# A change to a kernel

A Trainium2 kernel in raw Bass. Each change is traced through the code before it is run; then its result is given, and at the end why.

## The inputs

From the reference program:

~~~python
kernel_name = 'mk_adaln_ffn_d4_seqx_r4_9a1552'
~~~

The reference program's inputs, by name, type and shape:

~~~text
x: float32 [4, 512, 512]
fside_BxSxS_0: float32 [4, 512, 512]
cond_512: float32 [4, 128]
L0_cond_w: float32 [512]
L0_cond_u: float32 [512]
L0_ffn_w_router: float32 [512, 16]
L0_ffn_we1: float32 [16, 512, 256]
L0_ffn_we3: float32 [16, 512, 256]
L0_ffn_we2: float32 [16, 256, 512]
L0_ffn_ws1: float32 [512, 1024]
L0_ffn_ws3: float32 [512, 1024]
L0_ffn_ws2: float32 [1024, 512]
L1_cond_w: float32 [512]
L1_cond_u: float32 [512]
L1_ffn_w_router: float32 [512, 128]
L1_ffn_w_gate: float32 [512, 2048]
L1_ffn_w_up: float32 [512, 2048]
L1_ffn_w_down: float32 [256, 512]
L1_ffn_amplitudes: float32 [128, 8, 2]
L1_ffn_expert_scale: float32 [128]
L1_ffn_shared_w_gate: float32 [512, 512]
L1_ffn_shared_w_up: float32 [512, 512]
L1_ffn_shared_w_down: float32 [512, 512]
L2_cond_w: float32 [512]
L2_cond_u: float32 [512]
L2_ffn_w1: float32 [2048, 512]
L2_ffn_b1: float32 [2048]
L2_ffn_w2: float32 [512, 2048]
L2_ffn_b2: float32 [512]
L3_cond_w: float32 [512]
L3_cond_u: float32 [512]
L3_ffn_w_gate: float32 [2048, 512]
L3_ffn_w_up: float32 [2048, 512]
L3_ffn_w_down: float32 [512, 2048]
~~~

## The kernel

This version passes the check below. Parts that the changes do not touch are left out, as marked.

~~~python
import concourse.bass as bass
from concourse import mybir
F32 = mybir.dt.float32
F32R = mybir.dt.float32r
BF16 = mybir.dt.bfloat16
FP8 = mybir.dt.float8e4
U32 = mybir.dt.uint32
ALU = mybir.AluOpType
ACT = mybir.ActivationFunctionType
AX = mybir.AxisListType
RADD = bass.bass_isa.ReduceOp.add
P = 128
D = 512
C = D // P
NB = 4
S = 512
T = NB * S
Q = S // P
E0, K0 = 16, 4
E1, KB, K1 = 128, 8, 4
HU = 256
F = 2048
SHARED0 = 1024 // HU
SHARED1 = 512 // HU
BLOCK = 32
MAGIC = 12582912.0
# ... lines 27 to 29 left out
def at_least(engine, sem, value):
    if not (isinstance(value, int) and value <= 0):
        engine.wait_ge(sem, value)
def alone(engine, passed):
    engine.nop().then_inc(passed, 1)
def adaln_ffn_kernel(nc, A, out):
# ... lines 36 to 46 left out
    def sem(name):
        return nc.alloc_semaphore(name)
# ... lines 49 to 51 left out
    ratios = dram("ratios", [3, C * NB, P, S], F32)
# ... lines 53 to 59 left out
    XT = sb("XT", [P, C, T], F32)
# ... lines 61 to 68 left out
    wmean = sb("wmean", [P, 2], F32)
    both = place[0]
    Z = [sb("Zh", [P, C, T], F32R), sb("Zl", [P, C, T], F32R)]
# ... lines 72 to 78 left out
    sg = [sb(f"sg{m}", [P, S], F32) for m in range(2)]
# ... lines 80 to 89 left out
    uk = sb("uk", [P, S], F32)
    ek = sb("ek", [P, S], F32)
    ekv = sb("ekv", [P, S], F32)
    euk = sb("euk", [P, S], F32)
    eukv = sb("eukv", [P, S], F32)
    nf = sb("nf", [P, S], F32)
# ... lines 96 to 101 stand in the diff
        n = 4
        for k in shape[1:]:
            n *= k
# ... lines 105 to 123 left out
    mx = ax("mx", [P, Q])
# ... lines 125 to 146 left out
    tq = sb("tq", [P, D], F32)
    qz = sb("qz", [P, D], BF16)
# ... lines 149 to 170 left out
    bank = [nc.alloc_psum_tensor(f"bank{i}", [P, 512], F32) for i in range(8)]
# ... lines 172 to 193 left out
    s_nd = sem("s_nd")
    s_dd = sem("s_dd")
    s_rat = sem("s_rat")
    s_rst = [sem("s_rst0"), sem("s_rst1")]
    s_rld = [sem("s_rld0"), sem("s_rld1")]
# ... lines 199 to 204 stand in the diff
    s_wlo = sem("s_wlo")
    s_h = sem("s_h")
    s_silu = sem("s_silu")
# ... lines 208 to 211 left out
    s_gl = sem("s_gl")
    s_o = sem("s_o")
    s_x = sem("s_x")
# ... lines 215 to 246 left out
    s_t1 = sem("s_t1")
# ... lines 248 to 255 left out
    s_qz = sem("s_qz")
    s_xk = sem("s_xk")
    s_t3 = sem("s_t3")
# ... lines 259 to 290 left out
    N0 = 4 * (SHARED0 + E0)
    U1 = SHARED0 + E0
# ... lines 293 to 298 left out
    def w_parts(pool):
        w1, w3, w2 = pool
        a = w1.rearrange("(c p) h -> p c h", p=P)
        b = w3.rearrange("(c p) h -> p c h", p=P)
        parts = [[(slice(0, HU), a[:, 2 * r:2 * r + 2, :]), (slice(HU, 2 * HU), b[:, 2 * r:2 * r + 2, :])]
                 for r in range(2)]
        if w2 is not None:
            w = w2.rearrange("(m p) d -> p m d", p=P)
            parts.append([(0, w[:, 0:1, :]), (1, w[:, 1:2, :])])
        return parts
    def shared0_pool(u):
        return (A["L0_ffn_ws1"][:, u * HU:(u + 1) * HU], A["L0_ffn_ws3"][:, u * HU:(u + 1) * HU],
                A["L0_ffn_ws2"][u * HU:(u + 1) * HU, :])
    def shared1_pool(u):
        return (A["L1_ffn_shared_w_gate"][:, u * HU:(u + 1) * HU], A["L1_ffn_shared_w_up"][:, u * HU:(u + 1) * HU],
                A["L1_ffn_shared_w_down"][u * HU:(u + 1) * HU, :])
    w_rows = {
        "gate": A["L3_ffn_w_gate"], "up": A["L3_ffn_w_up"],
        "down": A["L3_ffn_w_down"].rearrange("o (q f) -> (o q) f", f=D),
# ... lines 318 to 326 stand in the diff
    LAYS = {0: 0, 1: 1, 2: 2, 4: 3, 5: 4, 6: 5}
    MXD = 10
    ALONG2 = [("w1", s) if s < 4 else ("w2", s - 4) for s in range(8)]
    def loops(engine, n):
        return engine.Fori(0, n)
    bz_t, bx, bh, bg, bu, bo, bq = bank[0], bank[1], bank[2:4], bank[4], bank[5], bank[6], bank[7]
    NT = T // P
# ... lines 334 to 338 left out
    def passes(engine, body):
        def stages(t):
            return "".join(s for s, lag in zip("ABCDE", (-1, 0, 1, 2, 3)) if 0 <= t - lag < NT)
# ... lines 342 to 355 left out
    def tail_sp(sp):
        sp.wait_ge(s_x, ALLX)
# ... lines 358 to 362 left out
        with nc.allow_non_contiguous_dma("a bias, once"):
            sp.dma_start(b2c[:, :], A["L2_ffn_b2"].rearrange("(c p) -> p c", p=P)).then_inc(s_tb, 16)
        load_ratio(1, r2[0], 0, s_r2[0])
        load_ratio(1, r2[1], 1, s_r2[1])
        sp.dma_start(b1b[:, :], A["L2_ffn_b1"].rearrange("(o f) -> o f", o=1).to_broadcast([P, F])).then_inc(s_tb, 16)
# ... lines 368 to 373 left out
        for t in range(NT + 3):
# ... lines 375 to 380 left out
            if t >= 3:
                e = t - 3
                sp.wait_ge(s_yo, e + 1)
                sp.dma_start(out[e // Q, (e % Q) * P:(e % Q + 1) * P, :].rearrange("p (c k) -> p c k", k=P),
                             XT[:, :, e * P:(e + 1) * P]).then_inc(s_out, 16)
        sp.wait_ge(s_out, 16 * NT)
    def tail_dve(v):
        v.wait_ge(s_x, ALLX)
        v.memset(magic[:, :], MAGIC).then_inc(s_mg, 1)
        def body(t, slot, stages):
            a, i, c, d, e = t + 1, t, t - 1, t - 2, t - 3
            sa, sb2 = stA[1 - slot], stA[slot]
            counts = {}
            def own(name, sem_, per, tile, ins):
                counts[name] = counts.get(name, 0) + 1
                ins.then_inc(sem_, 1)
                v.wait_ge(sem_, per * tile + counts[name])
# ... lines 398 to 412 stand in the diff
            if "B" in stages:
                for k in range(HC):
                    v.wait_ge(s_hp, HC * i + k + 1)
                    hk = hh[:, k * D:(k + 1) * D]
                    v.scalar_tensor_tensor(hk, bh[k % 2][:, :], sb2[:, 4:5], b1b[:, k * D:(k + 1) * D], ALU.mult, ALU.add).then_inc(s_hv, 1)
                    if k:
                        gelu_max(k - 1)
                gelu_max(HC - 1)
                v.wait_ge(s_hm, HC * i + HC)
                own_b(v.tensor_reduce(stB[:, 5:6], stB[:, 8:8 + HC], AX.X, ALU.max))
# ... lines 423 to 428 stand in the diff
                at_least(v, s_mzi, c)
                v.tensor_tensor(z3[:, :], sgk[:, :], bx[:, :], ALU.mult).then_inc(s_z3, 1)
                v.wait_ge(s_z3, c + 1)
                own_c(v.tensor_reduce(bz[0][:, :], blk(z3[:, :]), AX.X, ALU.max, apply_absolute_value=True))
                own_c(v.tensor_scalar(bz[1][:, :].bitcast(U32), bz[0][:, :].bitcast(U32), EXPONENT, None, ALU.bitwise_and))
                at_least(v, s_mz, c)
                own_c(v.tensor_scalar(bz[2][:, :], bz[1][:, :], TINY, 16.0, ALU.max, ALU.mult))
                v.reciprocal(bz[3][:, :], bz[2][:, :]).then_inc(s_bz, 1)
            if "E" in stages:
                v.wait_ge(s_op3, e + 1)
                v.tensor_tensor(tile_x(e), chan(bo), tile_x(e), ALU.add).then_inc(s_yo, 1)
            for k in range(HC):
                if "D" in stages:
                    if k == 0:
                        at_least(v, s_i8, 2 * d)
# ... lines 444 to 450 left out
                if "B" in stages and k < 2:
# ... lines 452 to 454 left out
                    v.tensor_scalar(qh[:, part], hh[:, part], MAGIC, 127.0, ALU.subtract, ALU.min).then_inc(s_qh, 1)
                if "D" in stages and k % 2:
                    part, blocks = slice(k // 2 * HH, (k // 2 + 1) * HH), slice(k // 2 * NI // 2, (k // 2 + 1) * NI // 2)
                    v.wait_ge(s_gv, HC * d + k + 1)
                    v.tensor_reduce(bi[0][:, blocks], blk(it[:, part]), AX.X, ALU.max, apply_absolute_value=True).then_inc(s_m3, 1)
            if "D" in stages:
# ... lines 461 to 466 left out
                v.reciprocal(bi[3][:, :], bi[2][:, :]).then_inc(s_m3, 1)
# ... lines 468 to 482 left out
            if "B" in stages:
                v.wait_ge(s_op2, i + 1)
                v.scalar_tensor_tensor(tile_x(i), chan(bo), stB[:, 7:8], tile_x(i), ALU.mult, ALU.add).then_inc(s_x2, 1)
        passes(v, body)
    def tail_act(act):
        act.wait_ge(s_x, ALLX)
        act.wait_ge(s_mg, 1)
        act.wait_ge(s_tb, 32)
        def begin(n):
            at_least(act, s_t1, n)
            at_least(act, s_t2, n)
            alone(act, s_passed["act"])
            act.activation(z2T[:, :, :], tile_x(n), ACT.Sigmoid).then_inc(s_sg2, 1)
            for c4 in range(C):
                last = act.activation(xcol[:, c4, :], XT[:, c4, bass.ds(n * P, P)], ACT.Identity, bias=b2c[:, c4:c4 + 1])
            last.then_inc(s_xc, 1)
        def body(t, slot, stages):
            a, i, c, d, e = t + 1, t, t - 1, t - 2, t - 3
            if isinstance(t, int) and t == -1:
                begin(0)
            if "C" in stages:
                act.wait_ge(s_x2, c + 1)
                at_least(act, s_z3, c)
# ... lines 506 to 511 stand in the diff
            for k in range(HC):
                if "B" in stages:
                    act.wait_ge(s_hv, HC * i + k + 1)
                    hk = hh[:, k * D:(k + 1) * D]
                    act.activation(hk, hk, ACT.Gelu).then_inc(s_ge, 1)
                if "E" in stages and k in (1, 3):
                    u = k // 2
                    act.wait_ge(s_t8, 2 * e + u + 1)
                    act.activation(ibT[:, u * HT:(u + 1) * HT, :].rearrange("p c t -> p (c t)"), bf(bq), ACT.Copy).then_inc(s_e8, 1)
            for k in range(HC):
                if "D" in stages:
                    act.wait_ge(s_gp, HC * d + k + 1)
                    at_least(act, s_gv, HC * d + k - 1)
                    act.activation(sl[k % 2][:, :], bg[:, :], ACT.Silu).then_inc(s_sl3, 1)
                if "B" in stages and k < 2:
                    part = slice(k * HH, (k + 1) * HH)
# ... lines 528 to 535 stand in the diff
                act.wait_ge(s_t6, c + 1)
                act.activation(mzT[:, :, :].rearrange("p c t -> p (c t)"), bf(bz_t)[:, 0:D], ACT.Copy).then_inc(s_e6, 1)
            if "B" in stages:
                for u in range(2):
                    act.wait_ge(s_t4, 2 * i + u + 1)
                    act.activation(qhT[:, u * HT:(u + 1) * HT, :].rearrange("p c t -> p (c t)"), bf((bq, bz_t)[u]), ACT.Copy).then_inc(s_e4, 1)
        passes(act, body)
    def tail_pool(g):
        g.wait_ge(s_x, ALLX)
        half = slice(NI // 2, NI)
        def ratio_mult(n, slot):
            g.wait_ge(s_sg2, n + 1)
            g.wait_ge(s_r2[slot], 8 * (n - slot) + 16)
            g.tensor_tensor(z2T[:, :, :], z2T[:, :, :], r2[slot][:, :, :], ALU.mult).then_inc(s_z2, 1)
        def body(t, slot, stages):
# ... lines 551 to 556 stand in the diff
                g.tensor_tensor(blk(mzi[:, :]), blk(z3[:, :]), wide_blk(bz[3][:, :], NZ), ALU.mult).then_inc(s_mzi, 1)
                g.wait_ge(s_mz8, c + 1)
# ... lines 559 to 566 stand in the diff
                g.wait_ge(s_i8, 2 * d + 2)
                at_least(g, s_t8, 2 * d)
                alone(g, s_passed["pool"])
                g.tensor_tensor(blk(ib[:, HH:F]), blk(i8[:, HH:F]), wide_blk(bi[2][:, half], NI // 2), ALU.mult).then_inc(s_ibg, 1)
        passes(g, body)
    def tail_pe(pe):
        pe.wait_ge(s_x, ALLX)
# ... lines 574 to 577 left out
        def body(t, slot, stages):
            a, i, c, d, e = t + 1, t, t - 1, t - 2, t - 3
            if "A" in stages:
                pe.wait_ge(s_z2, a + 1)
                turn(lambda k: z2T[:, k, :], C, bz_t, ident, s_t1)
                pe.wait_ge(s_xc, a + 1)
                at_least(pe, s_z3, c)
                turn(lambda k: xcol[:, k, :], C, bx, ident, s_t2)
            for k in range(HC):
                if "B" in stages:
                    if k == 0:
                        pe.wait_ge(s_e3, i + 1)
                        pe.wait_ge(s_wT, 16)
                    at_least(pe, s_hv, HC * i + k - 1)
# ... lines 592 to 601 left out
                if "C" in stages and k == 1:
                    if "A" in stages:
                        pe.wait_ge(s_xk, a + 1)
                    else:
                        pe.wait_ge(s_z3, c)
                    pe.wait_ge(s_r3[1 - slot], 8 * (c - (1 - slot)) + 16)
                    turn(lambda n: r3[1 - slot][:, n, :], C, bx, ident, s_t5)
            if "E" in stages:
                pe.wait_ge(s_wT, 16 * 5)
                pe.wait_ge(s_x2, min(t, NT) if isinstance(t, int) else t)
# ... lines 612 to 628 left out
            if "A" in stages:
                pe.wait_ge(s_qz, a + 1)
# ... lines 631 to 654 left out
    def _(sp):
        vec = lambda name: A[name].rearrange("(c p) -> p c", p=P)
        with nc.allow_non_contiguous_dma("channel tables, once"):
            sp.dma_start(condb[:, :], A["cond_512"].rearrange("(o b) k -> o (b k)", o=1).to_broadcast([P, NB * P])).then_inc(s_small, 16)
# ... lines 659 to 661 left out
        def portion(parts, r, q, slot):
            at_least(sp, s_wlo, q - 1)
            if not isinstance(q, int):
                alone(sp, s_passed["sp"])
            for where, src in parts[r]:
                dst = raw[slot][:, where:where + 1, :] if isinstance(where, int) else raw[slot][:, :, where]
                sp.dma_start(dst, src).then_inc(s_raw[slot], 16)
        def unit(pool, q0, slot0, n=3):
            parts = w_parts(pool)
            for r in range(n):
                portion(parts, r, q0 + r, (slot0 + r) % 2)
# ... lines 673 to 689 left out
        sp.wait_ge(s_rat, NB * C)
        sp.wait_ge(s_z, NB * C)
        sp.wait_ge(s_fst[0], 16 * 8)
        sp.wait_ge(s_fst[1], 16 * 8)
        sp.dma_start(rw_raw[:, :, 0:E0], A["L0_ffn_w_router"].rearrange("(c p) e -> p c e", p=P)).then_inc(s_rwl, 16)
# ... lines 695 to 698 left out
        for b in range(NB):
            sp.wait_ge(s_rev[2], b + 1)
            for q in range(Q):
                sp.dma_start(cw_rows[:, b * S + q * P:b * S + (q + 1) * P], cwT[32 * q:32 * q + E0, 0:P]).then_inc(s_cst, 16)
# ... lines 703 to 705 left out
        def along(j, s8):
            first = sum(len(ALONG[s]) for s in range(s8))
# ... lines 708 to 719 left out
        def cw_load(rows, row, tt, n, slot):
# ... lines 721 to 723 left out
            sp.dma_start(cwb[slot][:, :], src).then_inc(s_cwb[slot], 16)
# ... lines 725 to 730 left out
        def expert_pair(j, last):
            for s8 in range(8):
                if s8 in (0, 4):
                    a = s8 // 4
                    at_least(sp, s_gm, 13 + 6 * j + 3 * a)
                    sp.dma_start(kt[a][:, :], ft[bass.ds(2 * j + a, 1)].rearrange("o p f -> (o p) f")).then_inc(s_kt[a], 16)
                nj, par, tt = j + (s8 + 1) // 8, (s8 + 1) % 8 // 4, (s8 + 1) % 4
                if tt < 3 and not (last and s8 == 7):
                    pool = shared1_pool(0) if last and par == 1 else expert_pool(2 * nj + par + 1)
                    portion(w_parts(pool), tt, 15 + 6 * nj + 3 * par + tt, (15 + 3 * par + tt) % 2)
                ahead_cw(cw_rows, 16, j, s8, last)
                if s8 - 1 in LAYS:
                    k = LAYS[s8 - 1]
                    sp.wait_ge(s_rat, NB * C + 6 * j + k + 1)
                    sp.dma_start(ratios[k % 3, bass.ds(2 * j + k // 3, 1)].rearrange("o p f -> (o p) f"), ro[k % 2][:, :]).then_inc(s_rst[k % 2], 16)
                along(j, s8)
        with loops(sp, E0 // 2 - 1) as j:
            expert_pair(j, False)
        expert_pair(E0 // 2 - 1, True)
        sp.wait_ge(s_rst[0], 16 * 24)
        sp.wait_ge(s_rst[1], 16 * 24)
        for i in range(NB * C):
            if i >= 2:
                sp.wait_ge(s_zm, NB * C + i - 1)
            sp.dma_start(ro[i % 2][:, :], ratios[0, i]).then_inc(s_rld[i % 2], 16)
        sp.wait_ge(s_zm, 2 * NB * C)
        sp.wait_ge(s_kt[0], 16 * 8)
        sp.dma_start(rw_raw[:, :, :], A["L1_ffn_w_router"].rearrange("(c p) e -> p c e", p=P)).then_inc(s_rwl, 16)
        sp.dma_start(es[:, :], A["L1_ffn_expert_scale"].rearrange("(o e) -> o e", o=1).to_broadcast([P, E1])).then_inc(s_rwl, 16)
        sp.dma_start(amp[:, :, :], A["L1_ffn_amplitudes"]).then_inc(s_rwl, 16)
        unit(shared1_pool(1), 3 * U1 + 3, (3 * U1 + 3) % 2)
        def base_pool(k):
            cols = lambda w: w.rearrange("d (k h) -> k d h", h=HU)[bass.ds(k, 1)].rearrange("o d h -> (o d) h")
            return (cols(A["L1_ffn_w_gate"]), cols(A["L1_ffn_w_up"]), None)
        unit(base_pool(0), PQK, PQK % 2, 2)
        for b in range(NB):
            sp.wait_ge(s_rev[3], b + 1)
            sp.dma_start(ck_rows[:, b * S:(b + 1) * S], ckT[:, :]).then_inc(s_cst, 16)
        sp.wait_ge(s_cst, 16 * (NB * Q + NB))
        portion(w_parts(base_pool(1)), 0, PQK + 2, PQK % 2)
        cw_load(ck_rows, 0, 0, NK, 0)
        def base_pair(j, last):
            for s8 in range(8):
                ahead_cw(ck_rows, NK, j, s8, last)
                nj, npar, ntt = j + (s8 + 1) // 8, (s8 + 1) % 8 // 4, (s8 + 1) % 4
                if ntt < 2 and not (last and s8 in (3, 4, 7)):
                    q = PQK + 4 * nj + 2 * npar + 2 + ntt
                    portion(w_parts(base_pool(2 * nj + npar + 1)), ntt, q, ntt % 2)
# ... lines 779 to 795 left out
    def ratio_prep_dve(v, p, buf):
        at_least(v, s_euk, (p if isinstance(p, int) else 0))
        v.tensor_scalar(uk[:, :], buf[:, :], 30.0, None, ALU.min).then_inc(s_kc, 1)
    def lay_dve(v, s, p, l, i, buf):
# ... lines 800 to 802 left out
        v.tensor_scalar(uk[:, :], buf[:, :], one(ub), 30.0, ALU.add, ALU.min).then_inc(s_uk, 1)
# ... lines 804 to 807 left out
        v.tensor_tensor_scan(back[:, S - 1::-1], keep, ekv[:, S - 1::-1], 0.0, ALU.mult, ALU.add).then_inc(s_lay, 1)
        v.wait_ge(s_lay, 4 * s + 1)
        v.scalar_tensor_tensor(nf[:, :], back[:, 1:S + 1], one(dec), nf[:, :], ALU.mult, ALU.add).then_inc(s_lay, 1)
        v.tensor_tensor_scan(df[:, :], keep, ek[:, :], 0.0, ALU.mult, ALU.add)
        v.wait_ge(s_lay, 4 * s + 2)
        v.tensor_tensor_scan(back[:, S - 1::-1], keep, ek[:, S - 1::-1], 0.0, ALU.mult, ALU.add).then_inc(s_lay, 1)
        v.wait_ge(s_lay, 4 * s + 3)
        v.scalar_tensor_tensor(df[:, :], back[:, 1:S + 1], one(dec), df[:, :], ALU.mult, ALU.add).then_inc(s_lay, 1)
    def ratio_dve(v, s, i, dst):
        v.wait_ge(s_nd, 2 * s + 2)
        v.wait_ge(s_euk, s + 1)
        v.tensor_scalar(euk[:, :], euk[:, :], 1e-8, None, ALU.max).then_inc(s_dd, 1)
        v.wait_ge(s_dd, 2 * s + 1)
        v.reciprocal(uk[:, :], euk[:, :]).then_inc(s_dd, 1)
        v.wait_ge(s_dd, 2 * s + 2)
        v.scalar_tensor_tensor(dst, eukv[:, :], ncb[:, bass.ds(i, 1)], uk[:, :], ALU.mult, ALU.mult).then_inc(s_rat, 1)
    @block.vector
    def _(v):
        v.wait_ge(s_small, 16 * 9)
        v.tensor_reduce(tf[:, :], condb[:, :].rearrange("p (b k) -> p b k", k=P), AX.X, ALU.add).then_inc(s_tab, 1)
        v.wait_ge(s_taba, 3)
        v.tensor_scalar(hb_[:, :], tf[:, :], 0.5, 0.5, ALU.mult, ALU.add).then_inc(s_tab, 1)
        v.tensor_scalar(cb4[:, :], tf[:, :], 0.2, 0.8, ALU.mult, ALU.add).then_inc(s_tab, 1)
# ... lines 831 to 838 left out
        def z_mul(zi, par, src):
            v.wait_ge(s_sgm, zi + 1)
            v.tensor_tensor(sg[par][:, :], sg[par][:, :], src, ALU.mult).then_inc(s_zm, 1)
        def setup_batch(b):
            for c in range(C):
# ... lines 844 to 848 left out
                if not (isinstance(i, int) and i == 0):
                    ratio_dve(v, i - 1, i - 1, ro[(c + 1) % 2][:, :])
                    v.wait_ge(s_rat, i)
                    z_mul(i - 1, (c + 1) % 2, ro[(c + 1) % 2][:, :])
                v.tensor_scalar(uk[:, :], kt[c % 2][:, :], 30.0, None, ALU.min).then_inc(s_kc, 1)
# ... lines 854 to 859 left out
        v.wait_ge(s_rat, n)
        z_mul(n - 1, 1, ro[1][:, :])
        def gate(n, m, scale, ready):
            if ready is not None:
                v.wait_ge(s_scw, ready)
                v.tensor_tensor(sg[m][:, :], sg[m][:, :], hbk[m][1][:, :], ALU.mult).then_inc(s_g, 1)
            else:
                v.wait_ge(s_silu, 2 * n + m + 1)
                v.scalar_tensor_tensor(sg[m][:, :], sg[m][:, :], scale, hbk[m][1][:, :], ALU.mult, ALU.mult).then_inc(s_g, 1)
        def add_out(n, tt):
            for d in range(C):
                v.wait_ge(s_o, 4 * n + d + 1)
                xt = XT[:, d, tt * S:(tt + 1) * S]
                v.tensor_tensor(xt, xt, obk[d][:, :], ALU.add).then_inc(s_x, 1)
        def step(n, tt, scale, cnt=None, out=True):
            for m in range(2):
# ... lines 876 to 885 stand in the diff
            ins.then_inc(s_rd, 1)
            v.wait_ge(s_rd, rd[0])
        def router(layer, E):
# ... lines 889 to 898 left out
            v.tensor_tensor(RW[1][:, :, 0:E], rw_raw[:, :, 0:E], RW[0][:, :, 0:E].bitcast(F32), ALU.subtract).then_inc(s_rw, 1)
# ... lines 900 to 906 left out
            for b in range(NB):
# ... lines 908 to 913 left out
                v.tensor_tensor(pr, lg, wide(mx), ALU.subtract).then_inc(s_lgs, 1)
# ... lines 915 to 967 left out
        def expert_pair(j):
            for s8 in range(8):
# ... lines 970 to 977 left out
                if s8 in (0, 4):
                    a = s8 // 4
                    v.wait_ge(s_kt[a], 16 * (j + 1))
                    v.wait_ge(s_rat, 16 + 6 * j + 3 * a)
                    v.tensor_scalar(uk[:, :], kt[a][:, :], 30.0, None, ALU.min).then_inc(s_kc, 1)
                gate(n, 1, None, 2 * cnt + 2)
                if s8 in LAYS:
                    k = LAYS[s8]
                    if k % 3:
                        v.wait_ge(s_rat, 16 + 6 * j + k)
                    lay_dve(v, 16 + 6 * j + k, 16 + 2 * j + k // 3, 1 + k % 3, 2 * j + k // 3, kt[k // 3])
                add_out(n - 1, (tt - 1) % 4)
                first = sum(len(ALONG[s]) for s in range(s8))
                for k, (kind, _name, _a) in enumerate(ALONG[s8]):
                    if kind == "mx":
                        n_mx = sum(x[0] == "mx" for x in ALONG_FLAT[:first + k])
                        mx_tile(10 * j + first + k, N_MX * j + n_mx)
        with loops(v, E0 // 2) as j:
            expert_pair(j)
        add_out(N0 - 1, 3)
        v.wait_ge(s_ab, 32)
        v.tensor_reduce(absall[:, :], abssum[:, :, :], AX.X, ALU.add).then_inc(s_ws, 1)
        v.wait_ge(s_wsg, 1)
        v.tensor_scalar(wmean[:, :], absall[:, :], 1.0 / (F * D), 1e-5, ALU.mult, ALU.max).then_inc(s_ws, 1)
# ... lines 1002 to 1011 stand in the diff
        v.memset(Ssum[:, :, :], 0.0).then_inc(s_s0, 1)
        v.wait_ge(s_s0, 1)
        def base_pair(j):
            for s8 in range(8):
# ... lines 1016 to 1018 left out
                for m in range(2):
                    gate(n, m, None, 2 * cnt + m + 1)
                    v.wait_ge(s_g, 2 * n + m + 1)
                    st = Ssum[:, m, tt * S:(tt + 1) * S]
                    v.tensor_tensor(st, st, sg[m][:, :], ALU.add).then_inc(s_sadd, 1)
                which = 0 if ALONG2[s8][0] == "w1" else 1
# ... lines 1025 to 1028 left out
                v.tensor_scalar(wt[:, :], wt[:, :], -1.0, MAGIC, ALU.max, ALU.add).then_inc(s_wd, 1)
                v.wait_ge(s_wd, base + 2)
                v.wait_ge(s_wst, 16 * (48 + 8 * j + s8))
                v.tensor_scalar(wo[:, :], wt[:, :], MAGIC, None, ALU.subtract).then_inc(s_wq, 1)
        with loops(v, KB // 2) as j:
            base_pair(j)
        for tt in range(4):
            for d in range(C):
                v.wait_ge(s_o, 4 * (NOUT + tt) + d + 1)
                xt = XT[:, d, tt * S:(tt + 1) * S]
                v.tensor_tensor(xt, xt, obk[d][:, :], ALU.add).then_inc(s_x, 1)
        tail_dve(v)
    @block.scalar
    def _(a):
        a.wait_ge(s_tab, 1)
        a.wait_ge(s_small, 16 * 9)
        a.activation(tf[:, :], tf[:, :], ACT.Sigmoid).then_inc(s_taba, 1)
        a.activation(ew[:, :, :], wv_in[:, :, :], ACT.Exp).then_inc(s_taba, 1)
        a.wait_ge(s_taba, 2)
        a.activation(ew[:, :, :], ew[:, :, :], ACT.Exp, scale=-1.0).then_inc(s_taba, 1)
        a.wait_ge(s_tab, 4 + NB)
        def split_hi(q, half, slot, par, rows, free):
            a.wait_ge(s_raw[slot], 32 * (half + 1))
            for sem_, val in free:
                at_least(a, sem_, val)
            a.activation(W[par][0][:, rows:rows + 2, :], raw[slot][:, :, :], ACT.Copy).then_inc(s_whi, 1)
        def z_hi(zi, par, dst):
            a.wait_ge(s_zm, zi + 1)
            a.activation(dst, sg[par][:, :], ACT.Copy).then_inc(s_zh, 1)
        def zt(t, c, b):
            return t[:, c, bass.ds(b * S, S)]
        def setup_batch(b):
            for c in range(C):
# ... lines 1062 to 1066 left out
                a.activation(kt[c % 2][:, :], hbk[c // 2][c % 2][:, :], ACT.Copy).then_inc(s_fev, 1)
                a.wait_ge(s_kc, i + 1)
                a.activation(ek[:, :], uk[:, :], ACT.Exp).then_inc(s_ek, 1)
                a.wait_ge(s_uk, i + 1)
                a.activation(euk[:, :], uk[:, :], ACT.Exp).then_inc(s_euk, 1)
                a.wait_ge(s_tr, 8 * b + 4 + c + 1)
                a.activation(zt(XT, c, b), obk[c][:, :], ACT.Copy).then_inc(s_xev, 1)
                if not (isinstance(i, int) and i < 2):
                    a.wait_ge(s_z, i - 1)
                a.wait_ge(s_xev, i + 1)
                alone(a, s_passed["act"])
                a.activation(sg[c % 2][:, :], zt(XT, c, b), ACT.Sigmoid).then_inc(s_sgm, 1)
# ... lines 1079 to 1087 left out
        def half(n, m, sg_free, g_par=None):
            a.wait_ge(s_h, 2 * n + m + 1)
            at_least(a, *sg_free)
            a.activation(sg[m][:, :], hbk[m][0][:, :], ACT.Silu).then_inc(s_silu, 1)
            if g_par is not None:
                a.wait_ge(s_g, 2 * n + m + 1)
                at_least(a, s_o, 4 * n - 4)
                a.activation(G[g_par][0][:, m, :], sg[m][:, :], ACT.Copy).then_inc(s_gh, 1)
        def portion(U, par, r, q, half_, free_n=None):
            free = [(s_h, 8 * (U - 1))] if r < 2 else [(s_o, 16 * (U - 1))]
            split_hi(q, half_, (q if isinstance(q, int) else free_n) % 2, par, 2 * r, free)
# ... lines 1099 to 1102 left out
        def router(layer, E):
# ... lines 1104 to 1106 left out
            for b in range(NB):
                r = NB * layer + b
                a.wait_ge(s_rp[0], r + 1)
                a.activation(lgT[:, :], hbk[0][0][:, :], ACT.Copy).then_inc(s_rev[0], 1)
# ... lines 1111 to 1113 left out
                if layer:
                    a.activation(cwT[:, :], hbk[1][0][:, :], ACT.Copy).then_inc(s_rev[2], 1)
                    a.wait_ge(s_rp[3], b + 1)
                    if b:
                        a.wait_ge(s_cst, 16 * (NB * Q + b))
                    a.activation(ckT[:, :], hbk[1][1][0:KB, :], ACT.Copy).then_inc(s_rev[3], 1)
                else:
# ... lines 1121 to 1130 stand in the diff
                            if tt < 2:
                                q = PQK + tt
# ... lines 1133 to 1141 stand in the diff
        def expert_pair(j):
            for s8 in range(8):
                par, tt = s8 // 4, s8 % 4
                n = 16 + 8 * j + s8
                half(n, 0, (s_gl, 2 * n - 1), s8 % 2)
                if s8 in (0, 4):
                    a.wait_ge(s_kc, 16 + 2 * j + s8 // 4 + 1)
                    a.activation(ek[:, :], uk[:, :], ACT.Exp).then_inc(s_ek, 1)
                half(n, 1, (s_gl, 2 * n), s8 % 2)
                if tt < 3:
                    loc = 15 + 3 * par + tt
                    portion(5 + 2 * j + par, (5 + par) % 2, tt, 6 * j + loc, 3 * j + loc // 2, loc)
                if s8 in LAYS:
                    lay_act(16 + 6 * j + LAYS[s8])
                first = sum(len(ALONG[s]) for s in range(s8))
                for k, (kind, name, t) in enumerate(ALONG[s8]):
                    if kind == "abs":
                        a.wait_ge(s_wt, 16 * (10 * j + first + k + 1))
                        col = abssum[:, 0 if name == "w1" else 1, bass.ds(2 * j + t, 1)]
                        alone(a, s_passed["act"])
# ... lines 1162 to 1183 stand in the diff
                n = NK + 8 * j + s8
                for m in range(2):
                    cnt = 2 * (8 * j + s8) + m + 1 - 2
                    free = (s_sadd, cnt) if not (isinstance(cnt, int) and cnt <= 0) else (s_gl, 2 * NOUT)
                    if not isinstance(cnt, int) and s8 == 0:
                        a.wait_ge(s_gl, 2 * NOUT)
                    half(n, m, free)
                if tt < 2 and not (last and par == 1):
                    loc = PQK + 2 * par + 2 + tt
                    portion(UK + 2 * j + par + 1, (UK + par + 1) % 2, tt, 4 * j + loc, 2 * j + loc // 2, loc)
# ... lines 1194 to 1199 left out
        for tt in range(4):
# ... lines 1201 to 1204 left out
            a.activation(W[1][0][:, 2 * (tt % 2):2 * (tt % 2) + 2, :], Ssum[:, :, tt * S:(tt + 1) * S], ACT.Copy).then_inc(s_sh, 1)
        tail_act(a)
    @block.gpsimd
    def _(g):
# ... lines 1209 to 1214 left out
        def ekv_of(p, buf):
            g.wait_ge(s_ek, p + 1)
            g.tensor_tensor(ekv[:, :], ek[:, :], buf[:, :], ALU.mult).then_inc(s_ekv, 1)
        def lay(s, buf):
            g.wait_ge(s_euk, s + 1)
            g.tensor_tensor(eukv[:, :], euk[:, :], buf[:, :], ALU.mult).then_inc(s_gm, 1)
            g.wait_ge(s_lay, 4 * s + 2)
            g.wait_ge(s_gm, s + 1)
            g.tensor_tensor(eukv[:, :], nf[:, :], eukv[:, :], ALU.add).then_inc(s_nd, 1)
            g.wait_ge(s_lay, 4 * s + 4)
            g.tensor_tensor(euk[:, :], df[:, :], euk[:, :], ALU.add).then_inc(s_nd, 1)
        def z_lo(zi, par, dst, hi):
            g.wait_ge(s_zh, zi + 1)
            g.tensor_tensor(dst, sg[par][:, :], hi, ALU.subtract).then_inc(s_z, 1)
        def zt(t, c, b):
            return t[:, c, bass.ds(b * S, S)]
        def setup_batch(b):
            for c in range(C):
# ... lines 1233 to 1235 left out
                if not (isinstance(i, int) and i == 0):
                    cz, bz_ = ((c - 1), b) if c else (C - 1, b - 1)
                    z_lo(i - 1, (c + 1) % 2, zt(Z[1], cz, bz_), zt(Z[0], cz, bz_).bitcast(F32))
# ... lines 1239 to 1241 left out
        z_lo(NB * C - 1, 1, zt(Z[1], C - 1, NB - 1), zt(Z[0], C - 1, NB - 1).bitcast(F32))
        def split_lo(q, slot, par, rows):
            g.wait_ge(s_whi, q + 1)
            g.tensor_tensor(W[par][1][:, rows:rows + 2, :], raw[slot][:, :, :],
                            W[par][0][:, rows:rows + 2, :].bitcast(F32), ALU.subtract).then_inc(s_wlo, 1)
        for r in range(3):
            split_lo(r, r % 2, 0, 2 * r)
        def lo(n, m, par):
            g.wait_ge(s_gh, 2 * n + m + 1)
            g.tensor_tensor(G[par][1][:, m, :], sg[m][:, :], G[par][0][:, m, :].bitcast(F32), ALU.subtract).then_inc(s_gl, 1)
        def weigh(n, m, slot, half_):
# ... lines 1253 to 1263 stand in the diff
        shared_units(0, SHARED0)
        def expert_pair(j):
            for s8 in range(8):
# ... lines 1267 to 1269 left out
                lo(n, 0, s8 % 2)
# ... lines 1271 to 1273 left out
                lo(n, 1, s8 % 2)
# ... lines 1275 to 1277 left out
                if s8 in LAYS:
                    lay(16 + 6 * j + LAYS[s8], kt[LAYS[s8] // 3])
        with loops(g, E0 // 2) as j:
# ... lines 1281 to 1290 stand in the diff
                n = NK + 8 * j + s8
                for m in range(2):
                    weigh(n, m, s8 % 2, 32 + 4 * j + s8 // 2)
# ... lines 1294 to 1301 left out
        for tt in range(4):
            g.wait_ge(s_sh, tt + 1)
            r = 2 * (tt % 2)
            g.tensor_tensor(W[1][1][:, r:r + 2, :], Ssum[:, :, tt * S:(tt + 1) * S],
                            W[1][0][:, r:r + 2, :].bitcast(F32), ALU.subtract).then_inc(s_sl, 1)
# ... lines 1307 to 1309 left out
    def _(pe):
# ... lines 1311 to 1323 left out
        def hidden(n, par, tt, q=None, z=None):
# ... lines 1325 to 1327 left out
            if z is not None:
                pe.wait_ge(s_z, z)
# ... lines 1330 to 1339 left out
        def outputs(o, n, par, g_par, q=None):
            if q is not None:
                pe.wait_ge(s_wlo, q + 3)
            pe.wait_ge(s_gl, 2 * n + 2)
# ... lines 1344 to 1350 left out
        def step(n, par, tt, q_this, q_prev, z=None, out=True):
# ... lines 1352 to 1355 left out
        def shared_units(u0, nu, first, z0):
            for u in range(u0, u0 + nu):
                for tt in range(4):
                    z = z0 + C * (tt + 1) if first and u == u0 else None
                    step(4 * u + tt, u % 2, tt, 3 * u, None, z, out=not (first and u == u0 and tt == 0))
# ... lines 1361 to 1410 left out
        for tt in range(4):
            pe.wait_ge(s_sl, tt + 1)
            o = NOUT + tt
            for d in range(C):
                pe.wait_ge(s_x, 4 * (o - 1) + d + 1)
# ... lines 1416 to 1438 left out
~~~

## The check

Each version is built for the chip and then run in the instruction-level simulator with its race detector on. The run must end, and the outputs must be finite and agree with the reference within bounds. A version can fail by a data race, a semaphore race, a deadlock, NaN or inf, wrong values, a read of memory that it has not written, or a refusal by the build. The simulator fills memory that was never written with NaN and refuses most reads of bytes that still belong to an earlier tile.

## Change 1, to the kernel above

~~~diff
--- before.py
+++ after.py
@@ -96,6 +96,7 @@
     df = sb("df", [P, S], F32)
     back = sb("back", [P, S + 8], F32)
     ro = [sb(f"ro{u}", [P, S], F32) for u in range(2)]
+    zs = [uk, ek, ekv, euk]
     here = [aux]
     def ax(name, shape, dt=F32):
         t = sb(name, shape, dt, at=here[0])
@@ -199,6 +200,7 @@
     s_sgm = sem("s_sgm")
     s_zm = sem("s_zm")
     s_zh = sem("s_zh")
+    s_zs = sem("s_zs")
     s_z = sem("s_z")
     s_raw = [sem("s_raw0"), sem("s_raw1")]
     s_whi = sem("s_whi")
@@ -318,9 +320,9 @@
         "w1": A["L2_ffn_w1"], "w2": A["L2_ffn_w2"].rearrange("o (q f) -> (o q) f", f=D),
     }
     w_to = {"gate": wq_gate, "up": wq_up, "down": wq_down, "w1": wq1, "w2": wq2}
-    ALONG = {0: [("abs", "w1", 0)], 1: [("mx", "gate", 0)], 2: [("mx", "gate", 1)],
-             3: [("mx", "up", 0), ("abs", "w1", 1)], 4: [("abs", "w2", 0)], 5: [("mx", "up", 1)],
-             6: [("mx", "down", 0)], 7: [("mx", "down", 1), ("abs", "w2", 1)]}
+    ALONG = {0: [("abs", "w1", 0), ("abs", "w1", 1)], 1: [("mx", "gate", 0)], 2: [("mx", "gate", 1)],
+             3: [("mx", "up", 0)], 4: [("abs", "w2", 0), ("abs", "w2", 1)], 5: [("mx", "up", 1)],
+             6: [("mx", "down", 0)], 7: [("mx", "down", 1)]}
     ALONG_FLAT = [x for s in range(8) for x in ALONG[s]]
     N_MX = sum(x[0] == "mx" for x in ALONG_FLAT)
     N_AB = len(ALONG_FLAT) - N_MX
@@ -398,15 +400,6 @@
             own_a = lambda ins: own("a", s_ca, CA, a, ins)
             own_b = lambda ins: own("b", s_cb, CB, i, ins)
             own_c = lambda ins: own("c", s_cc, CC, c, ins)
-            if "A" in stages:
-                v.wait_ge(s_t1, a + 1)
-                own_a(v.tensor_reduce(sa[:, 0:1], bz_t[:, :], AX.X, ALU.max, apply_absolute_value=True))
-                own_a(v.tensor_scalar(sa[:, 1:2], sa[:, 0:1], 1e-5, 1.0 / 127.0, ALU.max, ALU.mult))
-                v.tensor_scalar(sa[:, 4:5], sa[:, 1:2], wmean[:, 0:1], None, ALU.mult)
-                own_a(v.reciprocal(sa[:, 2:3], sa[:, 1:2]))
-                own_a(v.tensor_scalar(tq[:, :], bz_t[:, :], sa[:, 2:3], MAGIC, ALU.mult, ALU.add))
-                at_least(v, s_t3, a)
-                v.tensor_scalar(qz[:, :], tq[:, :], MAGIC, 127.0, ALU.subtract, ALU.min).then_inc(s_qz, 1)
             def gelu_max(k):
                 v.wait_ge(s_ge, HC * i + k + 1)
                 v.tensor_reduce(stB[:, 8 + k:9 + k], hh[:, k * D:(k + 1) * D], AX.X, ALU.max, apply_absolute_value=True).then_inc(s_hm, 1)
@@ -423,6 +416,15 @@
                 own_b(v.tensor_scalar(stB[:, 5:6], stB[:, 5:6], 1e-5, 1.0 / 127.0, ALU.max, ALU.mult))
                 v.reciprocal(stB[:, 12:13], stB[:, 5:6]).then_inc(s_hs, 1)
                 own_b(v.tensor_scalar(stB[:, 7:8], stB[:, 5:6], wmean[:, 1:2], None, ALU.mult))
+            if "A" in stages:
+                v.wait_ge(s_t1, a + 1)
+                own_a(v.tensor_reduce(sa[:, 0:1], bz_t[:, :], AX.X, ALU.max, apply_absolute_value=True))
+                own_a(v.tensor_scalar(sa[:, 1:2], sa[:, 0:1], 1e-5, 1.0 / 127.0, ALU.max, ALU.mult))
+                v.tensor_scalar(sa[:, 4:5], sa[:, 1:2], wmean[:, 0:1], None, ALU.mult)
+                own_a(v.reciprocal(sa[:, 2:3], sa[:, 1:2]))
+                own_a(v.tensor_scalar(tq[:, :], bz_t[:, :], sa[:, 2:3], MAGIC, ALU.mult, ALU.add))
+                at_least(v, s_t3, a)
+                v.tensor_scalar(qz[:, :], tq[:, :], MAGIC, 127.0, ALU.subtract, ALU.min).then_inc(s_qz, 1)
             if "C" in stages:
                 v.wait_ge(s_sg3, c + 1)
                 v.wait_ge(s_t5, c + 1)
@@ -506,6 +508,8 @@
                 alone(act, s_passed["act"])
                 act.activation(chan(sgk), tile_x(c), ACT.Sigmoid).then_inc(s_sg3, 1)
             if "A" in stages:
+                if not (isinstance(a, int) and a == NT - 1):
+                    begin(a + 1)
                 act.wait_ge(s_t2, a + 1)
                 alone(act, s_passed["act"])
                 act.activation(tile_x(a), chan(bx), ACT.Copy).then_inc(s_xk, 1)
@@ -528,8 +532,6 @@
                     act.wait_ge(s_hs, i + 1)
                     act.activation(hh[:, part], hh[:, part], ACT.Identity, bias=magic[:, 0:1], scale=stB[:, 12:13]).then_inc(s_ht, 1)
             if "A" in stages:
-                if not (isinstance(a, int) and a == NT - 1):
-                    begin(a + 1)
                 act.wait_ge(s_t3, a + 1)
                 act.activation(qzT[:, :, :].rearrange("p c t -> p (c t)"), bf(bq)[:, 0:D], ACT.Copy).then_inc(s_e3, 1)
             if "C" in stages:
@@ -551,6 +553,8 @@
             a, c, d = t + 1, t - 1, t - 2
             if isinstance(t, int) and t == -1:
                 ratio_mult(0, 0)
+            if "A" in stages and not (isinstance(a, int) and a == NT - 1):
+                ratio_mult(a + 1, slot)
             if "C" in stages:
                 g.wait_ge(s_bz, c + 1)
                 at_least(g, s_mz8, c)
@@ -559,8 +563,6 @@
                 at_least(g, s_t6, c)
                 alone(g, s_passed["pool"])
                 g.tensor_tensor(blk(mzb[:, :]), blk(mz8[:, :]), wide_blk(bz[2][:, :], NZ), ALU.mult).then_inc(s_mz, 1)
-            if "A" in stages and not (isinstance(a, int) and a == NT - 1):
-                ratio_mult(a + 1, slot)
             if "D" in stages:
                 g.wait_ge(s_m3, 5 * d + 5)
                 g.tensor_tensor(blk(it[:, HH:F]), blk(it[:, HH:F]), wide_blk(bi[3][:, half], NI // 2), ALU.mult).then_inc(s_iug, 1)
@@ -876,10 +878,12 @@
                 gate(n, m, scale, None if cnt is None else 2 * cnt + m + 1)
             if out:
                 add_out(n - 1, (tt - 1) % 4)
-        def shared_units(u0, nu, scale, first):
+        def shared_units(u0, nu, scale, first, z_more=None):
             for u in range(nu):
                 for tt in range(4):
                     step(4 * (u0 + u) + tt, tt, scale, out=not (first and u == 0 and tt == 0))
+                    if z_more is not None and tt < 2:
+                        z_more(tt + 2)
         rd = [0]
         def mine(ins):
             rd[0] += 1
@@ -1002,10 +1006,15 @@
         v.wait_ge(s_ws, 2)
         v.reciprocal(wscale[:, :], wmean[:, :]).then_inc(s_ws, 1)
         v.wait_ge(s_ws, 3)
-        for i in range(NB * C):
-            v.wait_ge(s_rld[i % 2], 16 * (i // 2 + 1))
-            z_mul(NB * C + i, i % 2, ro[i % 2][:, :])
-        shared_units(U1, 1, 1.0, True)
+        def z_batch(b):
+            for i in range(b * C, (b + 1) * C):
+                v.wait_ge(s_rld[i % 2], 16 * (i // 2 + 1))
+                v.wait_ge(s_zs, i + 1)
+                z = zs[i % C][:, :]
+                v.tensor_tensor(z, z, ro[i % 2][:, :], ALU.mult).then_inc(s_zm, 1)
+        z_batch(0)
+        z_batch(1)
+        shared_units(U1, 1, 1.0, True, z_batch)
         router(1, E1)
         shared_units(U1 + 1, 1, 1.0, False)
         add_out(NOUT - 1, 3)
@@ -1121,10 +1130,12 @@
                     if b:
                         a.wait_ge(s_cst, 16 * Q * b)
                     a.activation(cwT[:, 0:P], hbk[1][0][:, 0:P], ACT.Copy).then_inc(s_rev[2], 1)
-        def shared_units(u0, nu, total):
+        def shared_units(u0, nu, z_more=None):
             for u in range(u0, u0 + nu):
                 for tt in range(4):
                     out_step(4 * u + tt, tt % 2)
+                    if z_more is not None and tt < 2:
+                        z_more(tt + 2)
                     if tt < 3:
                         q = 3 * (u + 1) + tt
                         if u + 1 >= UK:
@@ -1133,9 +1144,9 @@
                                 portion(u + 1, (u + 1) % 2, tt, q, q // 2)
                         else:
                             portion(u + 1, (u + 1) % 2, tt, q, q // 2)
-        shared_units(0, 2, None)
+        shared_units(0, 2)
         router(0, E0)
-        shared_units(2, 2, None)
+        shared_units(2, 2)
         def lay_act(s):
             a.wait_ge(s_uk, s + 1)
             a.activation(euk[:, :], uk[:, :], ACT.Exp).then_inc(s_euk, 1)
@@ -1162,22 +1173,23 @@
                         a.activation(wt[:, :], wt[:, :], ACT.Abs, accum_out=col).then_inc(s_ab, 1)
         with loops(a, E0 // 2) as j:
             expert_pair(j)
-        for i in range(NB * C):
-            b, c = i // C, i % C
-            zi = NB * C + i
-            if c == 0:
-                a.wait_ge(s_x, 4 * (N0 - NB + b + 1))
-            a.wait_ge(s_z, zi - 1)
-            if i == 0:
-                a.wait_ge(s_gl, 2 * N0)
-            a.activation(sg[i % 2][:, :], zt(XT, c, b), ACT.Sigmoid).then_inc(s_sgm, 1)
-            if i:
-                z_hi(zi - 1, (i - 1) % 2, zt(Z[0], (i - 1) % C, (i - 1) // C))
-        z_hi(2 * NB * C - 1, 1, zt(Z[0], C - 1, NB - 1))
-        a.wait_ge(s_z, 2 * NB * C)
-        shared_units(U1, 1, None)
+        def z_batch(b):
+            a.wait_ge(s_x, 4 * (N0 - NB + b + 1))
+            for c in range(C):
+                i = b * C + c
+                if b == 0:
+                    a.wait_ge(s_rat, NB * C + 6 * E0 // 2)
+                    a.wait_ge(s_nd, 2 * (NB * C + 6 * E0 // 2))
+                at_least(a, s_z, NB * C + i - 3 if b else 0)
+                a.activation(zs[c][:, :], zt(XT, c, b), ACT.Sigmoid).then_inc(s_zs, 1)
+            for c in range(C):
+                a.wait_ge(s_zm, NB * C + b * C + c + 1)
+                a.activation(zt(Z[0], c, b), zs[c][:, :], ACT.Copy).then_inc(s_zh, 1)
+        z_batch(0)
+        z_batch(1)
+        shared_units(U1, 1, z_batch)
         router(1, E1)
-        shared_units(U1 + 1, 1, None)
+        shared_units(U1 + 1, 1)
         def base_pair(j, last):
             for s8 in range(8):
                 par, tt = s8 // 4, s8 % 4
@@ -1253,11 +1265,13 @@
             g.wait_ge(s_silu, 2 * n + m + 1)
             g.wait_ge(s_cwb[slot], 16 * (half_ + 1))
             g.tensor_tensor(sg[m][:, :], sg[m][:, :], cwb[slot][:, :], ALU.mult).then_inc(s_scw, 1)
-        def shared_units(u0, nu):
+        def shared_units(u0, nu, z_more=None):
             for u in range(u0, u0 + nu):
                 for tt in range(4):
                     for m in range(2):
                         lo(4 * u + tt, m, tt % 2)
+                    if z_more is not None and u == u0 and tt < 2:
+                        z_more(tt + 2)
                     q = 3 * (u + 1) + tt
                     if tt < (3 if u + 1 < UK else 2):
                         split_lo(q, q % 2, (u + 1) % 2, 2 * tt)
@@ -1281,10 +1295,13 @@
             expert_pair(j)
         g.wait_ge(s_ws, 1)
         g.partition_all_reduce(absall[:, :], absall[:, :], P, RADD).then_inc(s_wsg, 1)
-        for i in range(NB * C):
-            z = (i % C, i // C)
-            z_lo(NB * C + i, i % 2, zt(Z[1], *z), zt(Z[0], *z).bitcast(F32))
-        shared_units(U1, SHARED1)
+        def z_batch(b):
+            for c in range(C):
+                g.wait_ge(s_zh, NB * C + b * C + c + 1)
+                g.tensor_tensor(zt(Z[1], c, b), zs[c][:, :], zt(Z[0], c, b).bitcast(F32), ALU.subtract).then_inc(s_z, 1)
+        z_batch(0)
+        z_batch(1)
+        shared_units(U1, SHARED1, z_batch)
         def base_pair(j, last):
             for s8 in range(8):
                 par, tt = s8 // 4, s8 % 4
~~~

### Trace

1. The diff, hunk by hunk.
- `zs = [uk, ek, ekv, euk]`: four [P, S] F32 SBUF buffers get a second use.
- New semaphore `s_zs`.
- `ALONG`: two "abs" entries move, from slot 3 to 0 and from slot 7 to 4. `ALONG_FLAT` still has 10 entries.
- Tail DVE: stage A moves behind stage B (`stA`, `tq`, `qz`, `bz_t`).
- Tail ACT: `begin(a + 1)` moves up, before the `s_t2` wait (`z2T`, `xcol`).
- Tail Pool: `ratio_mult(a + 1, slot)` moves in front of stage C.
- DVE: `shared_units` takes `z_more`; the 16-trip `z_mul` loop becomes `z_batch(0)`, `z_batch(1)`, with batches 2 and 3 inside unit U1.
- ACT: the same split; `Sigmoid` writes `zs[c]` in place of `sg[i % 2]`, and the waits `s_gl >= 2 * N0` and `s_z >= 2 * NB * C` go.
- Pool: the same split, `z_lo` becoming `z_batch`.
- SP and PE are unchanged.

2. `zs` at its first write: are the old readers of `uk`, `ek`, `ekv`, `euk` finished? ACT waits `s_rat` at 16 + 48 = 64 and `s_nd` at 128. `s_rat` rises once per ratio: 16 in setup and 6 * 8 in the expert loop, so 64 is the last one. Its increment sits on the instruction that reads `uk`, behind `s_dd` waits that cover `euk`. `s_nd` at 128 follows the last `s_lay` wait at 4 * 63 + 4, which comes after the scans that read `ek` and `ekv`. Closed for the printed users.

3. Reuse of `zs` between batches: for i = 4 the wait is `s_z >= 16 + 4 - 3` = 17, the Pool subtract of i = 0, which is the last reader of `zs[0]`. For i = 8 it is 21, the subtract of i = 4. For i = 15 it is 28, that of i = 11. Each matches the buffer i % 4. DVE waits `s_zs >= i + 1`, ACT waits `s_zm >= 16 + i + 1`, and Pool waits `s_zh >= 16 + i + 1`. The chain is ordered.

4. Does XT change while a late batch reads it? DVE multiplies batch 2 after step 0, having waited `s_zs` 9 to 12, so the sigmoid reads are over. The first `add_out` of unit U1 comes in step 1 and writes tt = 0; the one for tt = 2 comes in step 3. Closed. PE, for the first unit, waits `s_z` at z0 + 4 * (tt + 1), so hidden tt = 2 asks for the third batch explicitly.

5. Removed waits: `s_gl >= 2 * N0` protected `sg`, which the z work no longer writes, and `half` takes its own `sg_free`. Every z trip stood ahead of unit U1 on ACT's stream; batches 2 and 3 now stand inside the unit, so progress between engines has to be counted anew.

6. Progress, SP side. After the expert loop SP runs `for i in range(NB * C)`: from i = 2 it waits `s_zm >= NB * C + i - 1`, then loads `ro[i % 2]`. Next it waits `sp.wait_ge(s_zm, 2 * NB * C)`, i.e. 32. Only after that come the router tables and `unit(shared1_pool(1), 3 * U1 + 3, ...)`. With SHARED0 = 4 and E0 = 16, U1 = 20, so this unit brings q = 63, 64, 65.

7. Was q = 63 loaded earlier? In the last `expert_pair`, j = 7: for par = 1, q = 15 + 42 + 3 + tt = 60, 61, 62. The trip s8 = 7 is excluded by `not (last and s8 == 7)`. So q = 63 comes only from the unit behind the wait for 32.

8. ACT side, unit u = 20. The order in the changed loop is `out_step(80, 0)`, then `z_more(2)`, then `if tt < 3: q = 3 * (u + 1) + tt` = 63 and `portion(21, 1, 0, 63, 31)`. Within it `split_hi` executes `a.wait_ge(s_raw[slot], 32 * (half + 1))`: slot 1, 32 * 32 = 1024. Each portion adds two DMAs of 16, i.e. 32; odd q from 1 to 61 is 31 portions, 992. The value 1024 therefore needs q = 63. The definition of `UK` is left out; if `u + 1 >= UK` held, the portion would be `PQK + tt` at tt = 0, and SP loads `base_pool(0)` from `PQK` even later, also behind the same wait.

9. Can `s_zm` reach 32 without ACT passing that portion? `s_zm` is raised by `z_mul` 16 times in setup and by DVE `z_batch` four times per batch. After batches 0, 1 and 2 it stands at 16 + 12 = 28. Batch 3 on DVE waits `s_zs` from 13 up, and those increments come from ACT `z_batch(3)`, called as `z_more(3)` at tt = 1. On ACT's one instruction stream that is behind the tt = 0 portion, and also behind `out_step(81, ...)`.

10. Could DVE be further ahead? After batch 2 DVE enters step 1, whose first gate waits `s_silu >= 2 * 81 + 1`. That increment is ACT's Silu of step 81, also behind the blocked portion. Pool, after its own batch 2, waits in `split_lo(63, ...)` for `s_whi >= 64`, raised by the same blocked ACT copy. SP has issued `ro` for i = 13 (`s_zm >= 28`) and stands at i = 14, which needs 29. No printed line raises `s_zm`, `s_raw[1]` or `s_zs` from another engine.

11. The cycle: ACT waits for the raw weights of q = 63; SP waits for `s_zm` before loading them; DVE raises `s_zm` only after ACT's batch 3; ACT's batch 3 sits behind its wait. In the earlier order all 32 z products were finished before ACT reached that portion, so SP could proceed. No timing alters this.

12. Remaining places, briefly. `ALONG`: ACT counts 10 * j + first + k + 1 from the same table, and N_MX stays 6; SP's buffer handling in `along` is left out. Tail: `begin(a + 1)` waits `s_t1` and `s_t2` at a + 1, PE turns issued at the head of stage A from `z2T` and `xcol` already filled, so moving it forward adds no wait on later ACT work. DVE's stage A depends on `s_t1` and `s_t3` of the previous tile, neither behind the new position in the printed lines. The tail is in any case after unit U1.

13. Weighing: the buffers and counts of the new z chain hold, but the three-engine cycle at unit 20, tt = 0 is met on every schedule, before layer 1's router and the tail. The forecast is a hang with `s_zm` at 28 and `s_raw[1]` at 992.

Verdict before the run: it deadlocks (chance of passing: 3 in 100).

### Result

The version deadlocked.

~~~text
DeadlockException: Deadlock detected!
simulate(): machine quiescent with 58 timeline(s) still parked — deadlock:
  core 0 I-2928: parked on SemWait { wait: SyncWait { sync_type: semaphore, id: 141, ant_name: Some("s_silu"), wait_mode: sem_ge_imm, wait_value: Some(163), wait_reg: None }, receive_overhead_ns: 7 }
  core 0 I-5474: parked on SemWait { wait: SyncWait { sync_type: semaphore, id: 137, ant_name: Some("s_raw1"), wait_mode: sem_ge_imm, wait_value: Some(1024), wait_reg: None }, receive_overhead_ns: 4 }
  core 0 I-7105: parked on SemWait { wait: SyncWait { sync_type: semaphore, id: 138, ant_name: Some("s_whi"), wait_mode: sem_ge_imm, wait_value: Some(64), wait_reg: None }, receive_overhead_ns: 35 }
[cut]
~~~

## Trying a fix

Steps 6 to 11 found it: `s_raw1` at 1024 is ACT's, `s_whi` at 64 Pool's, `s_silu` at 163 likely PE's or DVE's; the list is cut. SP must load q = 63 and 64 before its ratio loop; `rw_raw` may also have to outwait Pool's `zs` reads, since its placement is left out.

~~~diff
--- before.py
+++ after.py
@@ -752,4 +752,6 @@
         sp.wait_ge(s_rst[0], 16 * 24)
         sp.wait_ge(s_rst[1], 16 * 24)
+        for r in range(2):
+            portion(w_parts(shared1_pool(1)), r, 3 * U1 + 3 + r, (3 * U1 + 3 + r) % 2)
         for i in range(NB * C):
             if i >= 2:
@@ -757,9 +759,10 @@
             sp.dma_start(ro[i % 2][:, :], ratios[0, i]).then_inc(s_rld[i % 2], 16)
         sp.wait_ge(s_zm, 2 * NB * C)
+        sp.wait_ge(s_z, 2 * NB * C)
         sp.wait_ge(s_kt[0], 16 * 8)
         sp.dma_start(rw_raw[:, :, :], A["L1_ffn_w_router"].rearrange("(c p) e -> p c e", p=P)).then_inc(s_rwl, 16)
         sp.dma_start(es[:, :], A["L1_ffn_expert_scale"].rearrange("(o e) -> o e", o=1).to_broadcast([P, E1])).then_inc(s_rwl, 16)
         sp.dma_start(amp[:, :, :], A["L1_ffn_amplitudes"]).then_inc(s_rwl, 16)
-        unit(shared1_pool(1), 3 * U1 + 3, (3 * U1 + 3) % 2)
+        portion(w_parts(shared1_pool(1)), 2, 3 * U1 + 5, (3 * U1 + 5) % 2)
         def base_pool(k):
             cols = lambda w: w.rearrange("d (k h) -> k d h", h=HU)[bass.ds(k, 1)].rearrange("o d h -> (o d) h")
~~~

Portions 63 and 64 wait for `s_wlo` at 62 and 63, both reached in the expert loop, so ACT passes to batch 3 and `s_zm` reaches 32. Portion 65 needs the split of 63 and stays behind. The wait for `s_z` at 32 depends on nothing loaded after it, and guards a likely overlap of router tables with `zs`. The risk left is a hidden race in the left-out lines, such as the tail's banks or the moved "abs" tiles. Chance of passing: 77 in 100.

The patched version failed with a data race.

~~~text
PsumBankConflict: PSUM bank conflict (core 0): PE WRITE(bank1) and the earlier Activation READ(bank1) both use PSUM bank 1, partitions 0-31, and nothing orders them: the earlier instruction is Activation instruction #770 and engine PE is only synchronized with Activation instructions through #769. Two engines may not access one 2048-byte PSUM bank within the same 32-partition quadrant at the same time, reads included and whether or not their bytes overlap (here partitions 0-127 on Activation and 0-127 on PE): the bank is one single-ported RAM per partition and the hardware does not arbitrate. On trn2 the NEFF runs to completion and NRT reports TRAINIUM_NC_ERROR_TYPE_PSUM_COLLISION (NRT_EXEC_COMPLETED_WITH_ERR, code 1004), a colliding read can return corrupted data and a colliding Activation or DVE write is mostly dropped; measured for every pairing of a PE write, an Activation read or write and a DVE read or write in one block, clean across quadrants and across banks. Order the two with a semaphore wait, or put them on different banks. (neuron-cc's scheduler fences such pairs, in a p
~~~

### A second try, on top of the first

The first fault is gone: the deadlock no longer shows, and one that it hid does. The message, cut at its end, has PE writing bank 1 while Activation #770 reads it, PE being ordered through #769 only. Likely this is the tail: `bx` is `bank[1]`, and `xcol` is turned into it behind `s_xc`. The moved `begin(a + 1)` now raises `s_xc` just before ACT copies `bx` into `tile_x(a)`, so that count no longer covers the copy. Stage C's `s_xk` wait covers it only from t = 1 on; at t = 0 and 1 stage A lacks any such wait. PE must wait for `s_xk` at a before that turn, which keeps `begin` early. The `bz_t` reader in stage A is covered by `s_qz`.

~~~diff
--- before.py
+++ after.py
@@ -584,4 +584,5 @@
                 turn(lambda k: z2T[:, k, :], C, bz_t, ident, s_t1)
                 pe.wait_ge(s_xc, a + 1)
+                at_least(pe, s_xk, a)
                 at_least(pe, s_z3, c)
                 turn(lambda k: xcol[:, k, :], C, bx, ident, s_t2)
~~~

The copy of tile a - 1 needs only `s_t2` at a, raised by PE one trip earlier, and ACT work that does not depend on this turn, so the wait closes no cycle. It orders the copy before the write at every trip, and its count is raised once per tile. The risk left is another order that the old place of `begin` or `ratio_mult` supplied to left-out PE or SP lines. Chance of passing: 80 in 100.

The patched version passed the check.

The run confirms both cures; the patched version was not run on a chip. "must load q = 63 and 64" is too wide: only q = 63 has to precede the wait for 29. The `s_z` wait is a guess at left-out placement, and was not tested alone. In the second try, the printed waits leave only t = 0 clearly open; for t = 1 a left-out PE wait for `qh` may already order the copy.

## Why change 1 failed

First rule: a cycle of waits through in-order streams hangs on every schedule. It follows from the code. In the passing kernel the whole z loop and `a.wait_ge(s_z, 2 * NB * C)` stood before the unit, so all products existed before ACT asked for the weights. A chip would hang too: the Trainium skill's page on debugging hangs names unsatisfiable semaphore waits.

Second rule: two engines may not use one PSUM bank in the same quadrant at once, by the message and the Trainium skill's page on PSUM. Before the change `begin(a + 1)` followed the copy on ACT's queue, so `s_xc` also meant that `bx` had been read.

The trace in hindsight. Steps 6 to 11 decided it. The values 28, 992 and SP's wait for 29 are derived, since the list is cut. The result settles step 8's doubt about the left-out `UK`: ACT's portion does wait for 1024.

Step 12 is incomplete. It asked only about added waits, but moving `begin(a + 1)` ahead of ACT's copy from `bx` removes an order: `s_xc` no longer implies the previous `s_xk`. The deadlock hid this. The second run's message fits it, and the patched version, with `at_least(pe, s_xk, a)`, passed. Step 4 rested on a left-out PE call for z0. In step 1, "SP and PE are unchanged" holds of their lines only: SP's `along` reads the changed `ALONG`.

To carry over. When a precomputation is split and part of it moved into a later unit, check that no load that the engines need before the moved part stands, on the loader's stream, behind a wait for that part; when an instruction moves ahead of another on its queue, list the orders its semaphore used to imply.
